# A change to a kernel

A Trainium2 kernel in raw Bass. Each change is traced through the code before it is run; then its result is given, and at the end why.

## The inputs

From the reference program:

~~~python
kernel_name = 'mk_vit_tower_d1_tok_img4096_r4_0de3b4'
~~~

The reference program's inputs, by name, type and shape:

~~~text
x: float32 [64, 128, 64, 2]
L0_tok_log_dt: float32 [128]
L0_tok_B: float32 [128, 64, 2]
L0_tok_inv_A_real: float32 [128, 64]
L0_tok_A_imag: float32 [128, 64]
L0_attn_wq: float32 [1024, 1024]
L0_attn_wk: float32 [256, 1024]
L0_attn_wv: float32 [256, 1024]
L0_attn_wo: float32 [1024, 1024]
L0_ffn_W_base: float32 [1024, 1024]
L0_ffn_b_base: float32 [1024]
L0_ffn_lora_A: float32 [16, 8, 1024]
L0_ffn_lora_B: float32 [16, 1024, 8]
L0_ffn_router_W: float32 [16, 1024]
L0_ffn_router_b: float32 [16]
L0_ffn_domain_prior: float32 [16]
L0_ffn_active: int32 [4]
~~~

## The kernel

This version passes the check below. Parts that the changes do not touch are left out, as marked.

~~~python
import math
from contextlib import ExitStack
import concourse.bass as bass
import numpy as np
from concourse import mybir
P = 128
ALU = mybir.AluOpType
ACT = mybir.ActivationFunctionType
AX_X = mybir.AxisListType.X
F32 = mybir.dt.float32
F16 = mybir.dt.float16
I32 = mybir.dt.int32
CB, T, NS, D = 64, 128, 64, 1024
L0 = 256
L1 = D // L0
CH = 8
NCH = T // CH
HQ, HKV, HD = 32, 8, 32
GR = HQ // HKV
KC = D // P
NQKV = (HQ + 2 * HKV) * HD
NQ, NO = NQKV // P, D // P
NE, NA, R = 16, 4, 8
AR = NA * R + NA
ROUND = 12582912.0
TURN = 6.2831850
XS = 512.0
LSHIFT = 2.0 ** -20
EPS = 1e-5
NEG = -3e38
SCALING = 2.0
C_ID, C_Q, C_L0, C_MASK, C_COS, C_SIN, C_E = 0, 128, 129, 385, 513, 545, 577
C_DR = C_E + 1
C_OWN = C_DR + R
C_ONE = C_OWN + 1
C_ALL = C_ONE + 1
def constants():
# ... lines 38 to 41 left out
    c[:, C_MASK:C_MASK + T] = np.where(np.arange(T)[None, :] <= np.arange(T)[:, None], 0.0, NEG)
    inv = (1.0 / np.float32(10000.0) ** (np.arange(0, HD, 2, dtype=np.float32) / HD)).astype(np.float32)
    ang = (np.arange(T, dtype=np.float32)[:, None] * inv[None, :]).astype(np.float32)
    cos, sin = np.cos(ang.astype(np.float64)), np.sin(ang.astype(np.float64))
    c[:, C_COS:C_COS + HD] = np.concatenate([cos, cos], 1).astype(np.float32) * LSHIFT
    c[:, C_SIN:C_SIN + HD] = np.concatenate([-sin, sin], 1).astype(np.float32) * LSHIFT
    c[0:NE, C_E] = np.arange(NE)
    c[:, C_DR:C_DR + R] = (np.arange(P)[:, None] % R) == np.arange(R)[None, :]
# ... lines 50 to 52 left out
def token_kernel(nc, sem, x, log_dt, b_re_im, inv_a, a_imag, const, ident, w, tok_h):
    with ExitStack() as ctx:
        def sb(name, shape, dt=F32):
            return ctx.enter_context(nc.sbuf_tensor(name, shape, dt))
        def pb(name, shape, dt=F32):
            return ctx.enter_context(nc.psum_tensor(name, shape, dt))
# ... lines 59 to 77 left out
        NT = 2 * L1 + 2
# ... lines 79 to 91 left out
        kout = ctx.enter_context(nc.sbuf_tensor("kout", [P, 2, 4, 2, L0], F32, side="right"))
# ... lines 93 to 103 left out
        s_tt = sem("tables_turned")
        s_tev = sem("tables_copied")
        s_tabc = sem("chunk_tables")
        s_swap = sem("x_swapped")
# ... lines 108 to 112 left out
        s_sin = sem("sine_ready")
        s_v = sem("v_ready")
        s_c2 = sem("second_c_copied")
        s_z1 = sem("z_first")
        s_z2 = sem("z_second")
        s_z = sem("z_ready")
        s_kp = sem("k_in_psum")
        s_part = sem("maxima_of_parts")
        s_kev = sem("k_copied")
        x_v = x.rearrange("c (j e) n r -> e c j (n r)", e=2)
        out_v = tok_h.rearrange("c h (q e l) -> e c h q l", e=2, l=L0)
        def chunks(eng, body):
            body(-1, 1)
            body(0, 0)
            body(1, 1)
            with eng.Fori(1, NCH // 2 - 2) as pair:
                body(pair * 2, 0)
                body(pair * 2 + 1, 1)
            for ch in range(NCH - 4, NCH):
                body(ch, ch % 2)
        def exists(ch):
            return not isinstance(ch, int) or 0 <= ch < NCH
        def by_step(c):
            return c.unsqueeze(2).to_broadcast([P, CH, L1, CB])
        def by_column(row, r):
            return tabc[:, r, row:row + L1].rearrange("p m h -> p h m").unsqueeze(3).to_broadcast([P, CH, L1, CB])
        block = ctx.enter_context(nc.Block())
        @block.sync
        def _(sp):
            sp.dma_start(const[:, :], ident).then_inc(s_tabin, 16)
            sp.dma_start(ldt[:, :], log_dt.rearrange("(h a) -> h a", a=1)).then_inc(s_tabin, 16)
            sp.dma_start(iar[:, :], inv_a).then_inc(s_tabin, 16)
            sp.dma_start(aim[:, :], a_imag).then_inc(s_tabin, 16)
            sp.dma_start(bri[:, :, :], b_re_im).then_inc(s_tabin, 16)
            def load_x(ch, r):
                for e in range(2):
                    sp.dma_start(xc[e * CB:(e + 1) * CB, r],
                                 x_v[e, :, bass.ds(ch * (CH // 2), CH // 2), :]).then_inc(s_xin[r], 16)
            load_x(0, 0)
            load_x(1, 1)
            at = 0
            for name in ("wq", "wk", "wv"):
                n = w[name].shape[0] // P
                sp.dma_start(w["raw_a"][:, at:at + n], w[name].rearrange("(i p) k -> p i k", p=P)).then_inc(w["qkv_in"], 16)
                at += n
            for h in range(HQ):
                at = h // 16 * 512 + h % GR * P + h // GR % 4 * HD
                sp.dma_start(w["raw_b"][:, :, at:at + HD],
                             w["wo"].rearrange("(i p) k -> p i k", p=P)[:, :, h * HD:(h + 1) * HD]).then_inc(w["wo_in"], 16)
            def body(ch, r):
                if not exists(ch):
                    return
                if exists(ch + 2):
                    sp.wait_ge(s_ct, ch + 1)
                    load_x(ch + 2, r)
                for g in range(CH // 4):
                    sp.wait_ge(s_kev, ch * CH + g * 4 + 4)
                    for e in range(2):
                        sp.dma_start(out_v[e, :, bass.ds(ch * CH + g * 4, 4)],
                                     kout[e * CB:(e + 1) * CB, g % 2]).then_inc(s_kst[g % 2], 16)
            chunks(sp, body)
        @block.gpsimd
        def _(pool):
            def swap(ch, r):
                pool.wait_ge(s_xin[r], (ch - r) * 16 + 32)
                if exists(ch - 2):
                    pool.wait_ge(s_ct, ch - 1)
                for a in range(2):
                    ins = nc.gpsimd.tensor_tensor(xs[:, r, :, :, a], xc[:, r, :, :, 1 - a],
                                                  const[:, C_ONE:C_ONE + 1].unsqueeze(1).to_broadcast([P, CH // 2, NS]), ALU.mult)
                ins.then_inc(s_swap, 1)
            def body(ch, r):
                if not exists(ch):
                    pool.wait_ge(s_tabin, 80)
                    swap(0, 0)
                    swap(1, 1)
                if not exists(ch + 1):
                    return
                nxt = 1 - r
                pool.wait_ge(s_c2, ch + 2)
                pool.wait_ge(s_tabc, ch + 2)
                if exists(ch):
                    pool.wait_ge(s_z, ch + 1)
                nc.gpsimd.tensor_tensor(z2[:, :], by_step(c2[:, :, :]), by_column(L1, nxt), ALU.mult).then_inc(s_z2, 1)
                pool.wait_ge(s_z2, ch + 2)
                pool.wait_ge(s_z1, ch + 2)
                nc.gpsimd.tensor_tensor(z[:, nxt], z[:, nxt], z2[:, :], ALU.add).then_inc(s_z, 1)
                if exists(ch) and exists(ch + 2):
                    swap(ch + 2, r)
# ... lines 202 to 206 left out
        def _(act):
            def step(ins):
                ins.then_inc(s_at, 1)
# ... lines 210 to 221 left out
            for i in range(2):
                nc.scalar.activation(tab[:, i * half:(i + 1) * half, :],
                                     tps[i][:, :, :, :].rearrange("p r a b -> p (r a b)")[:, 0:half * P]
                                     .rearrange("p (a b) -> p a b", b=P), ACT.Copy).then_inc(s_tev, 1)
            def body(ch, r):
                def decay(nxt):
                    act.wait_ge(s_tabc, ch + 2)
                    if exists(ch - 1):
                        act.wait_ge(s_kp, ch * CH)
                    for h in range(CH):
                        ins = nc.scalar.activation(v[:, nxt, h], const[:, C_L0:C_L0 + L0], ACT.Exp,
                                                   scale=tabc[:, nxt, NT - 2, h:h + 1])
                    ins.then_inc(s_e, 1)
                def sine(nxt):
                    act.wait_ge(s_f, ch + 2)
                    nc.scalar.activation(u[:, nxt], u[:, nxt], ACT.Sin, scale=TURN).then_inc(s_sin, 1)
                def copies(h0, h1):
                    for h in range(h0, h1):
                        act.wait_ge(s_kp, ch * CH + h + 1)
                        if h % 4 == 0 and (not isinstance(ch, int) or ch >= 1):
                            act.wait_ge(s_kst[h // 4 % 2], ch * 32)
                        nc.scalar.activation(kout[:, h // 4 % 2, h % 4], kps[h % 4][:, :, :], ACT.Copy).then_inc(s_kev, 1)
                parts = (decay, sine) if r else (sine, decay)
                if exists(ch + 1):
                    act.wait_ge(s_ct, ch + 2)
                    if exists(ch):
                        act.wait_ge(s_z2, ch + 1)
                    nc.scalar.activation(c2[:, :, :], ct2[:, 1 - r], ACT.Copy).then_inc(s_c2, 1)
                    parts[0](1 - r)
                if exists(ch):
                    copies(0, 3)
                if exists(ch + 1):
                    parts[1](1 - r)
                if exists(ch):
                    copies(3, CH)
            chunks(act, body)
        @block.vector
        def _(dve):
            n = [0]
            def step(ins):
                n[0] += 1
                ins.then_inc(s_dt, 1)
                dve.wait_ge(s_dt, n[0])
            V = nc.vector
            TS, TT, STT = V.tensor_scalar, V.tensor_tensor, V.scalar_tensor_tensor
# ... lines 267 to 311 left out
            step(TT(mix[:, 1], g0i, wim[:, :], ALU.mult))
            step(TT(gre[:, 1:L1], mix[:, 0], mix[:, 1], ALU.subtract))
            step(TT(mix[:, 2], g0r, wim[:, :], ALU.mult))
            step(TT(mix[:, 3], g0i, wre[:, :], ALU.mult))
            step(TT(gim[:, 1:L1], mix[:, 2], mix[:, 3], ALU.add))
            step(V.tensor_copy(tab_c[:, 0, 0:L1], gre[:, :]))
            step(TS(tab_c[:, 1, 0:L1], gre[:, :], -1.0, None, ALU.mult))
            step(TS(tab_c[:, 0, L1:2 * L1], gim[:, :], -1.0, None, ALU.mult))
            step(TS(tab_c[:, 1, L1:2 * L1], gim[:, :], -1.0, None, ALU.mult))
            step(V.tensor_copy(tab_c[:, 0, NT - 2], re[:, :]))
            step(V.tensor_copy(tab_c[:, 1, NT - 2], re[:, :]))
            V.tensor_copy(tab_c[:, 1, NT - 1], tab_c[:, 0, NT - 1]).then_inc(s_tabh, 1)
            dve.wait_ge(s_tev, 2)
            def body(ch, r):
                nxt = 1 - r
                if exists(ch + 1):
                    if exists(ch - 1):
                        dve.wait_ge(s_e, ch)
                        dve.wait_ge(s_z2, ch)
                    V.tensor_copy(tabc[:, nxt], tab[:, :, bass.ds((ch + 1) * CH, CH)]).then_inc(s_tabc, 1)
                    dve.wait_ge(s_tabc, ch + 2)
                    for h in range(CH):
                        ins = TS(u[:, nxt, h], const[:, C_L0:C_L0 + L0], tabc[:, nxt, NT - 1, h:h + 1],
                                 const[:, C_Q:C_Q + 1], ALU.mult, ALU.add)
                    ins.then_inc(s_u, 1)
                    dve.wait_ge(s_u, ch + 2)
                    TS(k[:, :], u[:, nxt], ROUND, -ROUND, ALU.add, ALU.add).then_inc(s_k, 1)
                    dve.wait_ge(s_k, ch + 2)
                    TT(u[:, nxt], u[:, nxt], k[:, :], ALU.subtract).then_inc(s_f, 1)
                if exists(ch):
                    dve.wait_ge(s_e, ch + 1)
                    dve.wait_ge(s_sin, ch + 1)
                    TT(v[:, r], v[:, r], u[:, r], ALU.mult).then_inc(s_v, 1)
                if exists(ch + 1):
                    dve.wait_ge(s_ct, ch + 2)
                    if exists(ch - 1):
                        dve.wait_ge(s_kp, ch * CH)
                    TT(z[:, nxt], by_step(ct1[:, nxt]), by_column(0, nxt), ALU.mult).then_inc(s_z1, 1)
                if exists(ch):
                    for i, (raw, come, all_in) in enumerate(((w["raw_a"], w["qkv_in"], 48), (w["raw_b"], w["wo_in"], 16 * HQ))):
                        if not isinstance(ch, int) or ch < 2:
                            dve.wait_ge(come, all_in)
                        n_part = raw.shape[1] * D // NCH
                        V.tensor_reduce(part_max[:, i, bass.ds(ch, 1)],
                                        raw[:, :, :].rearrange("p i k -> p (i k)")[:, bass.ds(ch * n_part, n_part)],
                                        AX_X, ALU.max, apply_absolute_value=True).then_inc(s_part, 1)
            chunks(dve, body)
            dve.wait_ge(s_part, 2 * NCH)
            for i in range(2):
                V.tensor_reduce(w["mx"][:, i:i + 1], part_max[:, i], AX_X, ALU.max).then_inc(w["s_mx"], 1)
        @block.tensor
        def _(pe):
            idt = const[:, C_ID:C_ID + P]
            pe.wait_ge(s_tabh, 1)
            for i in range(NT):
                half = NT // 2
                ps = tps[i // half][:, :, :, :].rearrange("p r a b -> p (r a b)")
                ins = nc.tensor.transpose(ps[:, i % half * P:(i % half + 1) * P], tab_h[:, i], idt)
                if i % half == half - 1:
                    ins.then_inc(s_tt, 1)
            pe.wait_ge(s_tev, 2)
            def turn_c(ch, r):
                pe.wait_ge(s_swap, ch + 1)
                if exists(ch - 2):
                    pe.wait_ge(s_z1, ch - 1)
                    pe.wait_ge(s_c2, ch - 1)
                for j in range(CH // 2):
                    for src, dst in ((xc, ct1), (xs, ct2)):
                        ins = nc.tensor.transpose(dst[:, r, 2 * j:2 * j + 2].rearrange("p a b -> p (a b)"),
                                                  src[:, r, j], idt)
                ins.then_inc(s_ct, 1)
            def body(ch, r):
                if exists(ch):
                    pe.wait_ge(s_z, ch + 1)
                    pe.wait_ge(s_v, ch + 1)
                    for h in range(CH):
                        if h >= 4 or exists(ch - 1):
                            pe.wait_ge(s_kev, ch * CH + (h - 3))
                        for q in range(2):
                            ins = nc.tensor.matmul(kps[h % 4][:, q], z[:, r, h, 2 * q:2 * q + 2].rearrange("p a b -> p (a b)"),
                                                   v[:, r, h], start=True, stop=True)
                        ins.then_inc(s_kp, 1)
                    if exists(ch + 2):
                        turn_c(ch + 2, r)
                else:
                    turn_c(0, 0)
                    turn_c(1, 1)
            chunks(pe, body)
S_QKV, S_O, S_B, S_AR, S_LB, U_SC, U_O, U_B, U_AR, U_L, P_QKV, P_O, P_B, P_AR, P_LB, N_SCALES = range(16)
def prepare_weights(nc, sem, w, keep):
    with ExitStack() as ctx:
        def sb(name, shape, dt=F32):
            return ctx.enter_context(nc.sbuf_tensor(name, shape, dt))
        def pb(name, shape, dt=F32):
            return ctx.enter_context(nc.psum_tensor(name, shape, dt))
        const, id16, scal, minus_half = keep["const"], keep["id16"], keep["scal"], keep["minus_half"]
        raw_a, raw_b = w["raw_a"], w["raw_b"]
        spare = keep["b_lo"][:, :, :].rearrange("p c n -> p (c n)").bitcast(F32).rearrange("p (i n) -> p i n", i=4)
        la, rw, lbt = spare[:, 0], spare[0:NE, 1], spare[:, 2]
# ... lines 411 to 423 left out
        ps_p = pb("ps_p", [P, 2, NA])
        s_in = [w["qkv_in"], w["wo_in"], sem("w_base_loaded"), sem("lora_b_loaded")]
        s_small = sem("small_weights_loaded")
        s_hot = sem("one_hots_step")
# ... lines 428 to 440 left out
        for i in range(NQ):
            for a in range(2):
                jobs.append((raw_a, i, a, "qkv"))
        for i in range(NO):
            for a in range(2):
                jobs.append((raw_b, i, a, "o"))
        for i in range(NO):
            for a in range(2):
                jobs.append((raw_a, i, a, "b"))
        TENSOR = {"qkv": 0, "o": 1, "b": 2}
        J_HOT, J_AR, J_LB, J_PICK, J_END = 14, 16, 2 * NQ, 2 * NQ + 6, 2 * NQ + 2 * NO
        block = ctx.enter_context(nc.Block())
        @block.sync
        def _(sp):
# ... lines 455 to 462 left out
            for c in range(KC):
                sp.dma_start(lb[:, c], w["lora_b"][:, c * P:(c + 1) * P, :].rearrange("e o r -> o e r")).then_inc(s_in[3], 16)
            half = NO // 2
            for i in range(2):
                sp.wait_ge(s_wt, 2 * half * (i + 1))
                sp.dma_start(raw_a[:, i * half:(i + 1) * half],
                             w["wb"][i * half * P:(i + 1) * half * P].rearrange("(i p) k -> p i k", p=P)).then_inc(s_in[2], 16)
        @block.gpsimd
        def _(pool):
            nc.gpsimd.memset(minus_half[:, :], -0.5)
            nc.gpsimd.memset(keep["shift"][:, :], LSHIFT).then_inc(s_cst, 1)
            pool.wait_ge(s_lmx, 1)
            nc.gpsimd.partition_all_reduce(mxa[:, 2:3], mx[:, 2:3], P, bass.bass_isa.ReduceOp.max).then_inc(s_all, 1)
            pool.wait_ge(s_lmx, 3)
            nc.gpsimd.partition_all_reduce(mxa[:, 3:5], mx[:, 3:5], P, bass.bass_isa.ReduceOp.max).then_inc(s_all, 1)
        @block.scalar
        def _(act):
            nc.scalar.activation(id16[:, :], const[:, C_ID:C_ID + P], ACT.Copy).then_inc(s_cst, 1)
            def high(j):
                raw, i, a, name = jobs[j]
                if i == 0 and a == 0:
                    act.wait_ge(s_scal[TENSOR[name]], 1)
                act.wait_ge(s_wt, j + 1)
                nc.scalar.activation(keep[name + "_hi"][:, 4 * a:4 * a + 4, i * P:(i + 1) * P], ring[j % 4][:, :, :],
                                     ACT.Copy, scale=scal[:, S_QKV + TENSOR[name]:S_QKV + TENSOR[name] + 1]).then_inc(s_whi, 1)
            for j in range(J_LB):
                high(j)
# ... lines 490 to 504 left out
        def _(dve):
            V = nc.vector
            TS, TT, STT = V.tensor_scalar, V.tensor_tensor, V.scalar_tensor_tensor
            n = [0]
            k = [0]
            def scale_step(ins):
                n[0] += 1
                ins.then_inc(s_sc, 1)
                dve.wait_ge(s_sc, n[0])
            def hot_step(ins):
                k[0] += 1
                ins.then_inc(s_hot, 1)
                dve.wait_ge(s_hot, k[0])
            def absmax(col, src):
                V.tensor_reduce(mx[:, col:col + 1], src, mybir.AxisListType.XY, ALU.max,
                                apply_absolute_value=True).then_inc(s_lmx, 1)
            def powers(c0, c1):
                m, p, s = mxa[:, c0:c1], scal[:, P_QKV + c0:P_QKV + c1], scal[:, c0:c1]
                scale_step(TS(m, m, 2.0 ** -20, None, ALU.max))
                scale_step(TS(p.bitcast(I32), m.bitcast(I32), 0x7F800000, None, ALU.bitwise_and))
                scale_step(TS(s.bitcast(I32), p.bitcast(I32), -1.0, float((127 + 14 + 127) << 23), ALU.mult, ALU.add))
            def col(i):
                return scal[:, i:i + 1]
            def low(j):
                raw, i, a, name = jobs[j]
                dve.wait_ge(s_whi, j + 1)
                cut = (slice(None), slice(4 * a, 4 * a + 4), slice(i * P, (i + 1) * P))
                STT(keep[name + "_lo"][cut], ring[j % 4][:, :, :], col(S_QKV + TENSOR[name]), keep[name + "_hi"][cut],
                    ALU.mult, ALU.subtract).then_inc(s_wlo, 1)
            dve.wait_ge(s_all, 1)
            powers(0, 1)
            scale_step(TT(col(U_SC), col(P_QKV), col(P_QKV), ALU.mult))
            TS(col(U_SC), col(U_SC), -1.0 / math.sqrt(HD) / 64.0, None, ALU.mult).then_inc(s_scal[0], 1)
            for j in range(J_HOT):
                low(j)
# ... lines 540 to 549 left out
            for j in range(J_HOT, 2 * NQ):
                low(j)
            powers(1, 2)
            STT(col(U_O), col(P_QKV), 2.0 ** -17, col(P_O), ALU.mult, ALU.mult).then_inc(s_scal[1], 1)
            dve.wait_ge(s_ps, 1)
            TS(prs[:, :], ps_p[:, 0], 1e-12, None, ALU.add).then_inc(s_pr, 1)
            for j in range(2 * NQ, J_LB + 2):
                low(j)
            dve.wait_ge(s_in[2], 32)
            absmax(2, raw_a[:, 0:NO, :])
            for j in range(J_LB + 2, J_PICK):
                low(j)
            dve.wait_ge(s_ps, 3)
            absmax(3, ps_ar[:, :, :])
            absmax(4, ps_b[:, :, :])
            for j in range(J_PICK, J_END):
                low(j)
            dve.wait_ge(s_all, 3)
            powers(2, 3)
            TS(col(U_B), col(P_B), 2.0 ** -14 / XS, None, ALU.mult).then_inc(s_scal[2], 1)
            powers(3, 5)
            scale_step(TS(col(U_AR), col(P_AR), 2.0 ** -14 / XS, None, ALU.mult))
            STT(col(U_L), col(P_AR), SCALING * 2.0 ** -17, col(P_LB), ALU.mult, ALU.mult).then_inc(s_scal[3], 1)
            dve.wait_ge(s_pr, 2)
            TT(keep["lp"][:, :], prs[:, :], ps_p[:, 1], ALU.add)
            dve.wait_ge(s_lbt, 4)
            for i in (1, 3):
                rows = slice(32 * i, 32 * i + 32)
                STT(keep["lbs"][rows, :], ps_b[rows].rearrange("p a b -> p (a b)"), scal[rows, S_LB:S_LB + 1],
                    keep["lbs"][rows, :], ALU.mult, ALU.subtract)
            STT(keep["ar_lo"][:, :, :], ps_ar[:, :, :], col(S_AR), keep["ar_hi"][:, :, :], ALU.mult, ALU.subtract)
            for j in range(J_END, len(jobs)):
                low(j)
        @block.tensor
        def _(pe):
            idt = const[:, C_ID:C_ID + P]
            def turn(j):
                raw, i, a, name = jobs[j]
                if i == 0 and a == 0:
                    pe.wait_ge(s_in[TENSOR[name]], {"qkv": 48, "o": 16 * HQ, "b": 32}[name])
                if j >= 4:
                    pe.wait_ge(s_wlo, j - 3)
                for c in range(4):
                    ins = nc.tensor.transpose(ring[j % 4][:, c], raw[:, i, (4 * a + c) * P:(4 * a + c + 1) * P], idt)
                ins.then_inc(s_wt, 1)
            for j in range(J_AR):
                turn(j)
            pe.wait_ge(s_sel, 1)
            for i in range(2):
                ins = nc.tensor.matmul(ps_p[:, i], prw[:, i], hot[:, :], start=True, stop=True)
            ins.then_inc(s_ps, 1)
            for c in range(KC):
                turn(J_AR + c)
                nc.tensor.matmul(ps_ar[:, c, 0:NA * R], la[:, c * P:(c + 1) * P],
                                 sel[:, 0].rearrange("p a r -> p (a r)"), start=True, stop=True)
                ins = nc.tensor.matmul(ps_ar[:, c, NA * R:AR], rw[:, c * P:(c + 1) * P], hot[:, :], start=True, stop=True)
            ins.then_inc(s_ps, 1)
            pe.wait_ge(s_in[3], 16 * KC)
            for c in range(KC):
                ins = nc.tensor.transpose(ps_b[:, c // 4, c % 4 * P:(c % 4 + 1) * P], lb[:, c].rearrange("p e r -> p (e r)"), idt)
            ins.then_inc(s_lbt, 1)
            for j in range(J_LB, J_PICK):
                turn(j)
            pe.wait_ge(s_lbt, 2)
            for i in range(2):
                ins = nc.tensor.matmul(ps_b[:, i], sel[:, :, :, :].rearrange("p i a r -> p (i a r)"),
                                       lbt[:, i * 512:(i + 1) * 512], start=True, stop=True)
            ins.then_inc(s_ps, 1)
            for j in range(J_PICK, len(jobs)):
                turn(j)
def tower(nc, sem, tok_h, keep, out):
    with ExitStack() as ctx:
        def sb(name, shape, dt=F32):
            return ctx.enter_context(nc.sbuf_tensor(name, shape, dt))
        def pb(name, shape, dt=F32):
            return ctx.enter_context(nc.psum_tensor(name, shape, dt))
        const, id16, scal, minus_half, shift = (keep[k] for k in ("const", "id16", "scal", "minus_half", "shift"))
        hin = sb("hin", [P, D])
        stats1 = sb("stats1", [P, 2, 6])
# ... lines 629 to 633 left out
        xt_lo = sb("xt_lo", [P, KC, P], F16)
        rope_a = sb("rope_a", [P, 2, 16, HD])
        rope_b = sb("rope_b", [P, 2, 16, HD])
        heads = sb("heads", [P, 5, 8, P], F16)
        stack = sb("stack", [P, 5, 8, P], F16)
        v_next = sb("v_next", [P, HKV * HD])
        v_cur = sb("v_cur", [P, HKV * HD])
        marks = sb("marks", [P, 4])
        masked = sb("masked", [P, 2, GR, T])
        negmax = sb("negmax", [P, 2, GR])
        probs = sb("probs", [P, 2, GR, T])
        sums = sb("sums", [P, 2, GR])
        rsum = sb("rsum", [P, 2, GR])
        probs_t = sb("probs_t", [P, 4, GR * T])
        at_hi = sb("at_hi", [P, 2, GR, T], F16)
        at_lo = sb("at_lo", [P, 2, GR, T], F16)
        hres = sb("hres", [P, D])
        r = sb("r", [P, D])
# ... lines 652 to 666 left out
        zt = sb("zt", [P, P], F16)
        score = [pb(f"score{i}", [P, GR, T]) for i in range(2)]
        turned = pb("turned", [P, GR, T])
        pv = pb("pv", [P, GR, T])
        bank_a = [pb(f"bank_a{i}", [P, 512]) for i in range(2)]
        bank_b = [pb(f"bank_b{i}", [P, 512]) for i in range(2)]
        s_score = sem("scores")
        s_turn = sem("probs_turned")
# ... lines 675 to 685 left out
        s_exp = sem("probs_ready")
        s_tev = sem("turned_probs_copied")
        s_ahi = sem("attention_high")
        s_vev = sem("v_copied")
        s_hhi = sem("heads_high")
# ... lines 691 to 693 left out
        s_lexp = sem("router_exp")
        s_zev = sem("turned_z_copied")
        s_max = sem("maxima_ready")
        s_rec = sem("sums_inverted")
        s_alo = sem("attention_low")
        s_rope = sem("rope_products")
        s_heads = sem("heads_ready")
# ... lines 701 to 714 left out
        s_rope2 = sem("rope_added")
        s_v = sem("v_taken")
        s_rstd1 = sem("rstd1")
        s_rstd2 = sem("rstd2")
# ... lines 719 to 722 left out
        MADE = {"k": 1, 0: 2, 1: 3, 2: 4, 3: 5}
        TURNED = {0: 1, 1: 2, "k": 3, 2: 4, 3: 5}
        def turns(eng, turn):
            for b in range(-2, 3):
                turn(b, b >= 0, b >= -1, True, b >= 1, b >= 2)
            with eng.Fori(3, CB - 2) as b:
                turn(b, True, True, True, True, True)
            for b in range(CB - 2, CB + 2):
                turn(b, b < CB, b < CB - 1, False, b <= CB, True)
        def some(n):
            return not isinstance(n, int) or n > 0
        def await_(eng, s, n):
            if some(n):
                eng.wait_ge(s, n)
        block = ctx.enter_context(nc.Block())
        @block.sync
        def _(sp):
            def turn(b, attention, qkv, norm, rest, finish):
                if norm:
                    await_(sp, s_xn, b + 2)
                    sp.dma_start(hin[:, :], tok_h[bass.ds(b + 2, 1)].rearrange("o t k -> (o t) k")).then_inc(s_hin, 16)
                if finish:
                    sp.wait_ge(s_lev, (b - 1) * 2)
                    sp.dma_start(out[bass.ds(b - 2, 1)].rearrange("o t k -> (o t) k"), r[:, :]).then_inc(s_out, 16)
                if attention:
                    await_(sp, s_wev, b * 2)
                    sp.dma_start(hres[:, :], tok_h[bass.ds(b, 1)].rearrange("o t k -> (o t) k")).then_inc(s_hres, 16)
            turns(sp, turn)
            sp.wait_ge(s_out, CB * 16)
        @block.gpsimd
        def _(pool):
            def turn(b, attention, qkv, norm, rest, finish):
                def normalise(u):
                    pool.wait_ge(s_rec, b * 8 + (u + 1))
                    pool.wait_ge(s_exp, b * 8 + (u + 1))
                    p = probs[:, u % 2]
                    nc.gpsimd.tensor_tensor(p, p, rsum[:, u % 2].unsqueeze(2).to_broadcast([P, GR, T]),
                                            ALU.mult).then_inc(s_norm, 1)
                def rope(j):
                    n, a, hs = b + 1, j % 2, 8 if j == 0 else 16
                    pool.wait_ge(s_rope, n * 3 + (j + 1))
                    nc.gpsimd.tensor_tensor(rope_a[:, a, 0:hs], rope_a[:, a, 0:hs], rope_b[:, a, 0:hs],
                                            ALU.add).then_inc(s_rope2, 1)
                if attention:
                    normalise(0)
                if norm:
                    pool.wait_ge(s_bn1, (b + 2) * 4 + 4)
                    nc.gpsimd.tensor_tensor(rstd1[:, :], var1[:, :], minus_half[:, :], ALU.pow).then_inc(s_rstd1, 1)
                if attention:
                    pool.wait_ge(s_vev, b + 1)
                    await_(pool, s_pv, b * 2)
                    nc.gpsimd.tensor_tensor(v_cur[:, :], v_next[:, :], shift[:, :].to_broadcast([P, HKV * HD]),
                                            ALU.mult).then_inc(s_v, 1)
                    normalise(1)
                    normalise(2)
                if qkv:
                    rope(0)
                if attention:
                    normalise(3)
                if rest:
                    pool.wait_ge(s_bn2, b * 4)
                    nc.gpsimd.tensor_tensor(rstd2[:, :], var2[:, :], minus_half[:, :], ALU.pow).then_inc(s_rstd2, 1)
                if attention:
                    normalise(4)
                if qkv:
                    rope(1)
                if attention:
                    normalise(5)
                if qkv:
                    rope(2)
                if attention:
                    normalise(6)
                if rest:
                    pool.wait_ge(s_yn, b)
                    nc.gpsimd.tensor_tensor(r[:, :], r[:, :], keep["bias"][:, :], ALU.add).then_inc(s_bias, 1)
                if attention:
                    normalise(7)
            turns(pool, turn)
        @block.scalar
        def _(act):
            A = nc.scalar.activation
            def turn(b, attention, qkv, norm, rest, finish):
                n, m, p = b + 1, b + 2, b - 1
                def exps(u):
                    act.wait_ge(s_max, b * 8 + (u + 1))
                    if u >= 2 or some(b):
                        act.wait_ge(s_turn, b * 8 + (u - 1))
                        act.wait_ge(s_rec, b * 8 + (u - 1))
                    for g in range(GR):
                        ins = A(probs[:, u % 2, g], masked[:, u % 2, g], ACT.Exp, bias=negmax[:, u % 2, g:g + 1],
                                scale=-1.0, accum_out=sums[:, u % 2, g:g + 1])
                    ins.then_inc(s_exp, 1)
                def copy_turned(c, u):
                    act.wait_ge(s_turn, c * 8 + (u + 1))
                    if u >= 4 or some(c):
                        act.wait_ge(s_pv, c * 2 + u // 4)
                    A(probs_t[:, u % 4], turned[:, :, :].rearrange("p g t -> p (g t)"), ACT.Copy).then_inc(s_tev, 1)
                def attention_high(c, a):
                    act.wait_ge(s_pv, c * 2 + (a + 1))
                    await_(act, s_w, c * 2)
                    A(at_hi[:, a], pv[:, :, :], ACT.Copy).then_inc(s_ahi, 1)
                def heads_high(c):
                    job = 0 if c == "k" else c // 2 + 1
                    act.wait_ge(s_rope2, n * 3 + (job + 1))
                    if some(n):
                        act.wait_ge(s_st, n * 5 - (5 - TURNED[c]))
                    if c == "k":
                        src = rope_a[:, 0, 0:8].unsqueeze(2).to_broadcast([P, 8, 2, HD])
                        dst = heads[:, 4].rearrange("p h (s w d) -> p h s w d", s=2, w=2)[:, :, :, 0]
                    else:
                        src = rope_a[:, job % 2, c % 2 * 8:c % 2 * 8 + 8].unsqueeze(2).to_broadcast([P, 8, 2, HD])
                        dst = heads[:, c, :, 0:2 * HD].rearrange("p h (s d) -> p h s d", s=2)
                    A(dst, src, ACT.Copy).then_inc(s_hhi, 1)
                def copy_stack(of, c):
                    at = 4 if c == "k" else c
                    act.wait_ge(s_st, of * 5 + TURNED[c])
                    if some(of):
                        act.wait_ge(s_score, of * 8 - (8 - min(2 * at + 2, 8)))
                    A(stack[:, at], bank_a[0 if c == 2 else 1][:, :].bitcast(F16).rearrange("p (h t) -> p h t", t=T),
                      ACT.Copy).then_inc(s_sev, 1)
                def high(dst, bank, i, ready, count, free, used, done):
                    act.wait_ge(ready, count + (i + 1))
                    await_(act, free, used)
                    A(dst[:, 4 * i:4 * i + 4], bank[:, :].rearrange("p (c t) -> p c t", c=4), ACT.Copy).then_inc(done, 1)
                def x_high(i):
                    high(xt_hi, bank_a[0], i, s_xt, m * 2, s_q, m * 2, s_xhi)
                def y_high(i):
                    high(yt_hi, bank_b[i], i, s_yt, p * 2, s_ff, p * 2, s_yhi)
# ... lines 851 to 862 left out
                if qkv:
                    act.wait_ge(s_kv, n + 1)
                    await_(act, s_v, n)
                    A(v_next[:, :], bank_a[0][:, HKV * HD:2 * HKV * HD], ACT.Copy).then_inc(s_vev, 1)
                if attention:
                    exps(2)
# ... lines 869 to 908 left out
                if rest:
                    act.wait_ge(s_zt, b)
                    await_(act, s_lo, p * 2)
                    A(zt[:, :], pv[:, 0, 0:P // 2].bitcast(F16), ACT.Copy).then_inc(s_zev, 1)
            turns(act, turn)
        @block.vector
        def _(dve):
            V = nc.vector
            TS, TT, STT = V.tensor_scalar, V.tensor_tensor, V.scalar_tensor_tensor
            def col(i):
                return scal[:, i:i + 1]
            def turn(b, attention, qkv, norm, rest, finish):
                n, m, p, f = b + 1, b + 2, b - 1, b - 2
                def maxima(u):
                    dve.wait_ge(s_score, b * 8 + (u + 1))
                    if u >= 2 or some(b):
                        dve.wait_ge(s_exp, b * 8 + (u - 1))
                    V.memset(marks[:, u % 2:u % 2 + 1], 0.0)
                    for g in range(GR):
                        ins = V.tensor_tensor_reduce(masked[:, u % 2, g], score[u % 2][:, g], const[:, C_MASK:C_MASK + T],
                                                     col(U_SC), 3e38, ALU.add, ALU.min, negmax[:, u % 2, g:g + 1])
                    ins.then_inc(s_max, 1)
                def invert(u):
                    dve.wait_ge(s_exp, b * 8 + (u + 1))
                    if u >= 2 or some(b):
                        dve.wait_ge(s_norm, b * 8 + (u - 1))
                    V.reciprocal(rsum[:, u % 2], sums[:, u % 2]).then_inc(s_rec, 1)
                def attention_low(c, a):
                    dve.wait_ge(s_ahi, c * 2 + (a + 1))
                    await_(dve, s_w, c * 2)
                    TT(at_lo[:, a], pv[:, :, :], at_hi[:, a], ALU.subtract).then_inc(s_alo, 1)
                def rope(j):
                    if j == 0:
# ... lines 942 to 946 left out
                    a = j % 2
                    if j == 2 or some(n):
                        done = n * 5 + (1 if j == 2 else 0)
                        dve.wait_ge(s_hhi, done)
                        dve.wait_ge(s_heads, done)
                    src = src.rearrange("p (h d) -> p h d", d=HD)
                    half = HD // 2
                    cos = const[:, C_COS:C_COS + HD].unsqueeze(1).to_broadcast([P, hs, HD])
                    TT(rope_a[:, a, 0:hs], src, cos, ALU.mult)
                    for lo, hi in ((0, half), (half, 0)):
# ... lines 957 to 959 left out
                def heads_low(c):
                    dve.wait_ge(s_hhi, n * 5 + MADE[c])
                    if c == "k":
                        at, full = 4, rope_a[:, 0, 0:8]
                        dst = heads[:, 4].rearrange("p h (s w d) -> p h s w d", s=2, w=2)[:, :, :, 1]
                    else:
                        at, full = c, rope_a[:, (c // 2 + 1) % 2, c % 2 * 8:c % 2 * 8 + 8]
                        dst = heads[:, c, :, 2 * HD:4 * HD].rearrange("p h (s d) -> p h s d", s=2)
                    hi = heads[:, at, :, 0:HD].unsqueeze(2).to_broadcast([P, 8, 2, HD])
                    TT(dst, full.unsqueeze(2).to_broadcast([P, 8, 2, HD]), hi, ALU.subtract).then_inc(s_heads, 1)
                def norm_stats(src, stats, mv, var, mark, s_bn, c, last):
                    for i in range(2):
                        if last is not None:
                            last(i)
                        V.bn_stats(stats[:, i], src[:, i * 512:(i + 1) * 512]).then_inc(s_bn, 1)
                    dve.wait_ge(s_bn, c * 4 + 2)
                    V.memset(mark, 0.0)
                    V.bn_aggr(mv[:, :], stats[:, :, :].rearrange("p a b -> p (a b)")).then_inc(s_bn, 1)
                    dve.wait_ge(s_bn, c * 4 + 3)
                    TS(var[:, :], mv[:, 1:2], EPS, 1.0 / (XS * XS), ALU.add, ALU.mult).then_inc(s_bn, 1)
                def low(dst, hi, bank, i, s_hi, count, done):
                    dve.wait_ge(s_hi, count + (i + 1))
                    TT(dst[:, 4 * i:4 * i + 4], bank[:, :].rearrange("p (c t) -> p c t", c=4), hi[:, 4 * i:4 * i + 4],
                       ALU.subtract).then_inc(done, 1)
                def add_wo(i):
                    dve.wait_ge(s_w, p * 2 + (i + 1))
                    if i == 0:
                        dve.wait_ge(s_hres, b * 16)
                        await_(dve, s_out, p * 16)
                    cut = slice(i * 512, (i + 1) * 512)
                    STT(r[:, cut], bank_b[1 - i][:, :], col(U_O), hres[:, cut], ALU.mult, ALU.add).then_inc(s_wev, 1)
                    dve.wait_ge(s_wev, p * 2 + (i + 1))
                def add_out(i, bank, scale, ready, before, count, done):
                    dve.wait_ge(ready, f * 2 + (i + 1))
                    dve.wait_ge(before, count)
                    cut = slice(i * 512, (i + 1) * 512)
                    STT(r[:, cut], bank[:, :], col(scale), r[:, cut], ALU.mult, ALU.add).then_inc(done, 1)
# ... lines 997 to 1011 left out
                if norm:
                    dve.wait_ge(s_rstd1, m + 1)
                    await_(dve, s_xt, m * 2)
                    TS(xn[:, :], hin[:, :], mv1[:, 0:1], rstd1[:, 0:1], ALU.subtract, ALU.mult).then_inc(s_xn, 1)
                if attention:
# ... lines 1017 to 1039 left out
                if rest:
                    dve.wait_ge(s_rstd2, b)
                    await_(dve, s_yt, p * 2)
                    TS(yn[:, :], r[:, :], mv2[:, 0:1], rstd2[:, 0:1], ALU.subtract, ALU.mult).then_inc(s_yn, 1)
                if attention:
# ... lines 1045 to 1061 left out
                if rest:
                    dve.wait_ge(s_ar, b)
                    STT(logit[:, :], bank_b[0][:, NA * R:AR], col(U_AR), keep["lp"][:, :], ALU.mult, ALU.add).then_inc(s_zd, 1)
                    dve.wait_ge(s_zd, p * 4 + 1)
                    V.tensor_reduce(lmax[:, :], logit[:, :], AX_X, ALU.max, negate=True).then_inc(s_lmax, 1)
                if attention:
                    invert(6)
                if rest:
# ... lines 1070 to 1076 left out
                    dve.wait_ge(s_z, b)
                    await_(dve, s_zt, p)
                    zb = za[:, :].unsqueeze(1).to_broadcast([P, 2, NA * R])
                    V.tensor_copy(zs[:, 0], zb).then_inc(s_zd, 1)
                    dve.wait_ge(s_zd, p * 4 + 4)
                    TT(zs[:, 1], zb, zs[:, 0], ALU.subtract).then_inc(s_zs, 1)
                if norm:
                    low(xt_lo, xt_hi, bank_a[0], 0, s_xhi, m * 2, s_xlo)
                if attention:
                    maxima(7)
                if qkv:
                    heads_low(2)
                    heads_low(3)
                if attention:
                    invert(7)
                if norm:
                    low(xt_lo, xt_hi, bank_a[0], 1, s_xhi, m * 2, s_xlo)
            turns(dve, turn)
        @block.tensor
        def _(pe):
            MM = nc.tensor.matmul
            idt = const[:, C_ID:C_ID + P]
            def turn(b, attention, qkv, norm, rest, finish):
                n, m, p, f = b + 1, b + 2, b - 1, b - 2
                def scores(u):
                    if u in (0, 4, 6):
                        pe.wait_ge(s_sev, b * 5 + {0: TURNED["k"], 4: TURNED[2], 6: TURNED[3]}[u])
                    if u >= 2 or some(b):
                        pe.wait_ge(s_max, b * 8 + (u - 1))
                    for g in range(GR):
                        h = u * GR + g
                        ins = MM(score[u % 2][:, g], stack[:, h // 8, h % 8], stack[:, 4, u], start=True, stop=True)
                    ins.then_inc(s_score, 1)
                def turn_probs(c, u):
                    pe.wait_ge(s_norm, c * 8 + (u + 1))
                    if u > 0 or some(c):
                        pe.wait_ge(s_tev, c * 8 + u)
                    for g in range(GR):
                        ins = nc.tensor.transpose(turned[:, g], probs[:, u % 2, g], idt)
                    ins.then_inc(s_turn, 1)
                def attend(c, a):
                    pe.wait_ge(s_tev, c * 8 + (4 * a + 4))
                    pe.wait_ge(s_v, c + 1)
                    if a == 1 or some(c):
                        pe.wait_ge(s_ahi, c * 2 + a)
                        pe.wait_ge(s_alo, c * 2 + a)
                    if a == 1:
                        await_(pe, s_zev, c)
                    for k in range(4):
                        ins = MM(pv[32 * k:32 * k + 32].rearrange("p g t -> p (g t)"),
                                 v_cur[:, (4 * a + k) * HD:(4 * a + k + 1) * HD], probs_t[:, k],
                                 start=True, stop=True, tile_position=(0, 32 * k))
                    ins.then_inc(s_pv, 1)
                def dense(bank, lhs, name, cols, part, done):
                    hi, lo = keep[name + "_hi"], keep[name + "_lo"]
                    for c in range(4 * part, 4 * part + 4):
                        for i, (x, w) in enumerate(((lhs[0], hi), (lhs[0], lo), (lhs[1], hi))):
                            ins = MM(bank, x(c), w[:, c, cols], start=(c == 0 and i == 0), stop=(c == KC - 1 and i == 2))
                    if part == 1:
                        ins.then_inc(done, 1)
                def by_chunk(t):
                    return lambda c: t[:, c]
                xt = (by_chunk(xt_hi), by_chunk(xt_lo))
                yt = (by_chunk(yt_hi), by_chunk(yt_lo))
                at = tuple((lambda t: lambda c: t[:, c // 4, c % 4])(t) for t in (at_hi, at_lo))
                def kv(part):
                    if part == 0:
                        pe.wait_ge(s_xhi, n * 2 + 2)
                        pe.wait_ge(s_xlo, n * 2 + 2)
                        if some(n):
                            pe.wait_ge(s_sev, b * 5 + TURNED[2])
                    dense(bank_a[0][:, :], xt, "qkv", slice(1024, 1536), part, s_kv)
                def q(j, part):
                    if j == 0 and part == 0:
                        await_(pe, s_sev, n * 5)
                    elif part == 0:
                        pe.wait_ge(s_rope, n * 3 + 1)
                        pe.wait_ge(s_vev, n + 1)
                    dense(bank_a[1 - j][:, :], xt, "qkv", slice(j * 512, (j + 1) * 512), part, s_q)
                def wo(j, part):
                    if j == 0 and part == 0:
                        pe.wait_ge(s_ahi, p * 2 + 2)
                        pe.wait_ge(s_alo, p * 2 + 2)
                    if part == 0 and some(p):
                        pe.wait_ge(s_lev, p * 2 - (1 - j))
                    dense(bank_b[1 - j][:, :], at, "o", slice(j * 512, (j + 1) * 512), part, s_w)
                def turn_heads(of, c, free):
                    pe.wait_ge(s_heads, of * 5 + MADE[c])
                    for s, count in free:
                        pe.wait_ge(s, count)
                    bank = bank_a[0 if c == 2 else 1][:, :].bitcast(F16)
                    for h in range(8):
                        ins = nc.tensor.transpose(bank[:, h * T:(h + 1) * T], heads[:, 4 if c == "k" else c, h], id16[:, :])
                    ins.then_inc(s_st, 1)
                def turn_norm(src, bank, i, done):
                    for c in range(4):
                        ins = nc.tensor.transpose(bank[:, c * T:(c + 1) * T], src[:, (4 * i + c) * P:(4 * i + c + 1) * P], idt)
                    ins.then_inc(done, 1)
                def ffn(j, part):
                    dense(bank_b[1 - j][:, :], yt, "b", slice(j * 512, (j + 1) * 512), part, s_ff)
                def lora(j):
                    pe.wait_ge(s_fev, f * 2 + (j + 1))
                    MM(bank_b[1 - j][:, :], zt[:, :], keep["lbs"][:, j * 512:(j + 1) * 512],
                       start=True, stop=True).then_inc(s_lo, 1)
                if attention:
                    scores(0)
                if finish:
                    pe.wait_ge(s_z, f + 1)
                    ffn(1, 0)
                    pe.wait_ge(s_zev, f + 1)
                    lora(0)
                if attention:
# ... lines 1189 to 1208 left out
                if rest:
                    wo(0, 0)
                if attention:
                    turn_probs(b, 1)
                if rest:
                    wo(0, 1)
                if attention:
                    scores(3)
                if rest:
                    wo(1, 0)
                if attention:
                    turn_probs(b, 2)
                if rest:
                    wo(1, 1)
                if attention:
                    scores(4)
# ... lines 1225 to 1275 left out
                if rest:
                    pe.wait_ge(s_zs, b)
                    used = b * 2 + 1 if attention else b * 2
                    pe.wait_ge(s_ahi, used)
                    pe.wait_ge(s_alo, used)
                    nc.tensor.transpose(pv[:, 0, 0:P // 2].bitcast(F16), zs[:, :, :, :].rearrange("p a b c -> p (a b c)"),
                                        id16[:, :]).then_inc(s_zt, 1)
            turns(pe, turn)
def vit_tower_kernel(nc, x, log_dt, b_re_im, inv_a, a_imag, wq, wk, wv, wo, wb, b_base, lora_a, lora_b,
                     router_w, router_b, prior, active, const_in, out):
    tok_h = nc.dram_tensor("tok_h", [CB, T, D], F32).ap()
    with ExitStack() as ctx:
        def sem(name):
            return ctx.enter_context(nc.semaphore(name))
        def sb(name, shape, dt=F32):
            return ctx.enter_context(nc.sbuf_tensor(name, shape, dt))
        const = sb("const", [P, C_ALL])
        raw_scope = ctx.enter_context(ExitStack())
        raw_a = raw_scope.enter_context(nc.sbuf_tensor("raw_a", [P, NQ, D], F32, side="right"))
        raw_b = raw_scope.enter_context(nc.sbuf_tensor("raw_b", [P, NO, D], F32, side="right"))
        weights = {"wq": wq, "wk": wk, "wv": wv, "wo": wo, "wb": wb, "b_base": b_base, "lora_a": lora_a,
                   "lora_b": lora_b, "router_w": router_w, "router_b": router_b, "prior": prior, "active": active,
                   "raw_a": raw_a, "raw_b": raw_b, "qkv_in": sem("qkv_loaded"), "wo_in": sem("wo_loaded"),
# ... lines 1299 to 1311 left out
_INS = ['x', 'L0_tok_log_dt', 'L0_tok_B', 'L0_tok_inv_A_real', 'L0_tok_A_imag', 'L0_attn_wq', 'L0_attn_wk', 'L0_attn_wv',
        'L0_attn_wo', 'L0_ffn_W_base', 'L0_ffn_b_base', 'L0_ffn_lora_A', 'L0_ffn_lora_B', 'L0_ffn_router_W',
        'L0_ffn_router_b', 'L0_ffn_domain_prior', 'L0_ffn_active']
def kernel(**inputs):
# ... lines 1316 to 1321 left out
    for name in _INS:
        a = _np.ascontiguousarray(inputs[name])
        arrays[f"in_{name}_dram"] = a
        args.append(nc.dram_tensor(f"in_{name}_dram", a.shape, _mybir.dt.from_np(a.dtype), kind="ExternalInput").ap())
    arrays["constants_dram"] = constants()
    args.append(nc.dram_tensor("constants_dram", (P, C_ALL), F32, kind="ExternalInput").ap())
    args.append(nc.dram_tensor("out_0_dram", (CB, T, D), F32, kind="ExternalOutput").ap())
# ... lines 1329 to 1332 left out
~~~

## The check

Each version is built for the chip and then run in the instruction-level simulator with its race detector on. The run must end, and the outputs must be finite and agree with the reference within bounds. A version can fail by a data race, a semaphore race, a deadlock, NaN or inf, wrong values, a read of memory that it has not written, or a refusal by the build. The simulator fills memory that was never written with NaN and refuses most reads of bytes that still belong to an earlier tile.

## Change 1, to the kernel above

~~~diff
--- before.py
+++ after.py
@@ -155,10 +155,7 @@
                 n = w[name].shape[0] // P
                 sp.dma_start(w["raw_a"][:, at:at + n], w[name].rearrange("(i p) k -> p i k", p=P)).then_inc(w["qkv_in"], 16)
                 at += n
-            for h in range(HQ):
-                at = h // 16 * 512 + h % GR * P + h // GR % 4 * HD
-                sp.dma_start(w["raw_b"][:, :, at:at + HD],
-                             w["wo"].rearrange("(i p) k -> p i k", p=P)[:, :, h * HD:(h + 1) * HD]).then_inc(w["wo_in"], 16)
+            sp.dma_start(w["raw_b"][:, :, :], w["wo"].rearrange("(i p) k -> p i k", p=P)).then_inc(w["wo_in"], 16)
             def body(ch, r):
                 if not exists(ch):
                     return
@@ -348,7 +345,7 @@
                         dve.wait_ge(s_kp, ch * CH)
                     TT(z[:, nxt], by_step(ct1[:, nxt]), by_column(0, nxt), ALU.mult).then_inc(s_z1, 1)
                 if exists(ch):
-                    for i, (raw, come, all_in) in enumerate(((w["raw_a"], w["qkv_in"], 48), (w["raw_b"], w["wo_in"], 16 * HQ))):
+                    for i, (raw, come, all_in) in enumerate(((w["raw_a"], w["qkv_in"], 48), (w["raw_b"], w["wo_in"], 16))):
                         if not isinstance(ch, int) or ch < 2:
                             dve.wait_ge(come, all_in)
                         n_part = raw.shape[1] * D // NCH
@@ -586,7 +583,7 @@
             def turn(j):
                 raw, i, a, name = jobs[j]
                 if i == 0 and a == 0:
-                    pe.wait_ge(s_in[TENSOR[name]], {"qkv": 48, "o": 16 * HQ, "b": 32}[name])
+                    pe.wait_ge(s_in[TENSOR[name]], {"qkv": 48, "o": 16, "b": 32}[name])
                 if j >= 4:
                     pe.wait_ge(s_wlo, j - 3)
                 for c in range(4):
@@ -1123,9 +1120,9 @@
                     if a == 1:
                         await_(pe, s_zev, c)
                     for k in range(4):
-                        ins = MM(pv[32 * k:32 * k + 32].rearrange("p g t -> p (g t)"),
-                                 v_cur[:, (4 * a + k) * HD:(4 * a + k + 1) * HD], probs_t[:, k],
-                                 start=True, stop=True, tile_position=(0, 32 * k))
+                        for g in range(GR):
+                            ins = MM(pv[g * HD:(g + 1) * HD, k], v_cur[:, (4 * a + k) * HD:(4 * a + k + 1) * HD],
+                                     probs_t[:, k, g * T:(g + 1) * T], start=True, stop=True, tile_position=(0, g * HD))
                     ins.then_inc(s_pv, 1)
                 def dense(bank, lhs, name, cols, part, done):
                     hi, lo = keep[name + "_hi"], keep[name + "_lo"]
~~~

### Trace

1. The hunks in order.
 - Sync queue, token kernel: 32 DMAs per head into `raw_b[:, :, at:at+HD]` become one DMA over `raw_b[:, :, :]`. The columns lose their permutation, and `wo_in` ends at 16 instead of 512.
 - Vector body, token kernel: the wait value on `wo_in` goes from `16 * HQ` to 16.
 - Tensor `turn(j)` in `prepare_weights`: the value for "o" goes from `16 * HQ` to 16.
 - `attend(c, a)`: four matmuls of N=512 into partitions 32k become sixteen of N=128 into `pv[g*HD:(g+1)*HD, k]`, with tile position `(0, g*HD)`. It touches `pv`, `v_cur`, `probs_t` and `s_pv`.

2. The new DMA's shapes. `raw_b` is [128, NO=8, 1024]. `wo` is 1024 rows, and the removed lines sliced its columns up to HQ*HD = 1024, so the rearranged source is [128, 8, 1024]. The shapes match and every byte of `raw_b` is named once. The slowest dims are 128 and 128, so 16 engines share the DMA. Each contiguous run is 4 KiB, with 1024 runs in all, far below the 65,535 descriptors per engine that the Trainium skill's DMA page sets as the limit. Float32 goes to float32, so no cast is needed on the Sync queue.

3. Does any reader see `raw_b` before it lands? The semaphore now receives exactly one increment of 16 from one DMA. A wait for 16 therefore means that every engine's share has landed. Vector at ch = 0 runs `dve.wait_ge(come, all_in)` with 16 before its first reduce of `raw_b`. At ch = 1 and in the Fori trips it waits again, already met. For the last four chunks, which are ints ≥ 2, it does not wait, but the same queue passed the wait at ch = 0. Tensor waits at its first "o" job (i = 0, a = 0) for `s_in[1]`, which is `w["wo_in"]`, at 16. Both printed waits were changed, and neither asks for 512 any longer, so no wait is left that cannot be met. Lines 455-462 and 1299-1311 are left out; no further wait on this semaphore is printed.

4. Semaphore race? With one producer DMA there is no second DMA whose early engine counts could fill the 16. The hazard of a shared semaphore does not arise for `wo_in`; it is weaker here than with 32 DMAs.

5. The maxima. Vector reduces slices of `n_part = 8*1024/16 = 512` elements per partition; 16 chunks cover all 8192. A permutation of columns does not change which values are reduced: the final reduce over `part_max[:, 1]` is the same maximum, so the scale S_O keeps its value.

6. The contraction layout of the weights. `turn` transposes `raw[:, i, (4a+c)*P : ...]` into `ring`, and `high` writes `o_hi[:, 4a:4a+4, i*P:...]`. So chunk C of `o_hi`, partition p, is column C*128 + p of `raw_b`. Now that column is the plain one: head h = (C*128+p)//32 = 4C + p//32, with d = p % 32.
 Before, h = 21 gave at = 512 + 1*128 + 1*32 = 672, i.e. chunk 5, partition 32. Now it sits at 21*32 = 672. This coincides by symmetry, so another head is the better test: h = 6 was at 2*128 + 1*32 = 288 (chunk 2, partition 32) and is now at 192 (chunk 1, partition 64). The weight layout has really moved.

7. Does the attention output move the same way? `wo` reads `t[:, c // 4, c % 4]`, so chunk C takes `at_hi[:, a, C%4]` with a = C//4. `attention_high` copies `pv[:, :, :]` to `at_hi[:, a]` unchanged, and `attention_low` subtracts in the same layout. In the new `attend`, `pv[g*32+d, k, t]` comes from `v_cur` columns of KV head 4a+k and `probs_t[:, k, g*T:(g+1)*T]`.
 `copy_turned(c, u)` fills `probs_t[:, u % 4]` from `turned` as "p (g t)", so slot k holds u = 4a+k and block g holds group member g. `scores` has h = u*GR + g. The head is therefore 4(4a+k)+g.
 Weights: chunk 4a+k, partition 32g+d, is head 4(4a+k)+g. They agree. For h = 6: u = 1, g = 2, so a = 0, k = 1, partition 64, as in step 6. For the last, h = 31: a = 1, k = 3, g = 3, chunk 7, partition 96; column 992 = 7*128 + 96. They agree.

8. Are the matmul operands legal? The stationary operand is `v_cur` [128, 32], the moving one is [128, 128] at unit step, and the output is [32, 128] from partition 32g. K = 128 places the row at 0, and the column tile 32g equals the output's start partition (0, 32, 64, 96), as the Trainium skill's TensorE page demands. `pv` is [128, 4, 128] float32 = 2048 bytes, one bank; index k runs 0 to 3 over a dim of GR = 4, within bounds. Each output is 512 bytes inside that bank.

9. Does `start=True` of k = 1 destroy k = 0 in the same quadrant? Four matmuls now write each quadrant at different columns, each with start. The Trainium skill's PSUM page says that such a matmul clears bits over bank × quadrant and leaves the bytes it does not write readable. Every matmul here is a complete group, start and stop both set, so nothing adds onto an earlier part. All 4 quadrants × 4 column blocks are written, so the copy of the whole `pv` reads no stale element.

10. Do neighbouring tiles collide? All sixteen share row group 0 with the full 128 rows and differ only in column tile. Different column tiles may write one bank on disjoint partitions; the forbidden case is different row tiles, absent here. Consecutive k at the same g write disjoint columns from one engine, and PSUM writes land in issue order.

11. `s_pv` is incremented once, on the last of sixteen: k = 3, g = 3. Matmuls complete in program order, so the increment covers all of them. The counts stay two per item, and users such as `act.wait_ge(s_pv, c * 2 + (a + 1))` are unaffected.

12. Are the waits before `attend` still sufficient? `s_tev >= c*8 + 4a + 4` covers all four `probs_t` slots: 4 at c=0,a=0; 8 at a=1. `s_v >= c+1` covers `v_cur`. For c=0,a=0 there is no old `pv` reader; for a=1 it waits `s_ahi` and `s_alo` at 1; for c=1,a=0 at 2. Reuse of `probs_t` is held by `s_pv` at `c*2 + u//4` in `copy_turned`, and `v_cur` by `await_(pool, s_pv, b * 2)`.
 The transpose of `zs` also writes `pv[:, 0, 0:64]`. Its reader's `s_zev` is awaited in `attend` for a = 1 before any of the sixteen, so the new first write at k = 0 is covered.

13. Weighing. The two layout changes cancel head by head, the counts agree, and the operands fit. The riskiest new access is four starting matmuls per quadrant of the `pv` bank; it closes because each has `start=True, stop=True` on disjoint columns and only bits are cleared. Rounding order in the contraction shifts slightly, which the bounds should absorb. The left-out lines hold no printed sign of another user of the old order. The forecast is that the version passes.

Verdict before the run: it passes the check (chance of passing: 94 in 100).

### Result

The version passed the check.

## Why change 1 passed

A near version failed with a data race:

~~~text
RaceCondition: Single-core race (core 0)
READ(probs_t) without proper synchronization with prior op WRITE(probs_t) which is Activation instruction #400, but this READ is only synchronized with Activation instructions through #395.
Prior Instruction I-2479 : ACT Activation wait:S[probs_turned]>=4 out=[dt.float32@probs_t_set+1536:[[2048, 128], [1, 512]]] in=[dt.float32@turned_set:[[512, 128], [1, 512]], 0, 1, 0] func=ActivationFunctionType.Copy  update:S[turned_probs_copied]++1
[cut]
~~~

From that version to this one:

~~~diff
--- before.py
+++ after.py
@@ -1113,4 +1113,11 @@
                     ins.then_inc(s_turn, 1)
                 def attend(c, a):
+                    pe.wait_ge(s_tev, c * 8 + (4 * a + 4))
+                    pe.wait_ge(s_v, c + 1)
+                    if a == 1 or some(c):
+                        pe.wait_ge(s_ahi, c * 2 + a)
+                        pe.wait_ge(s_alo, c * 2 + a)
+                    if a == 1:
+                        await_(pe, s_zev, c)
                     for k in range(4):
                         for g in range(GR):
~~~

The tensor queue could most easily break in `attend`: sixteen matmuls now read `probs_t` and `v_cur` and overwrite `pv`, and the waits in front of them order them after the other engines' earlier work. `pe.wait_ge(s_tev, c * 8 + (4 * a + 4))` holds the reads until all four slots are copied, 4 for c=0, a=0.

The near version lacks the whole group of waits there. Its message blames a WRITE(probs_t) by an Activation copy waiting `S[probs_turned]>=4` at offset `1536`. Slots are GR*T = 512 elements, so that is slot 3, u=3 of c=0, whose completion is the fourth `s_tev` increment. The unnamed reader is likely a k=3 matmul of `attend(0, 0)`. `turn_probs` waits only `c * 8 + u`, so turning u=3 asks for 3 copies, which fits slot 3 being the unordered one.

The rule comes from the code, the message and the Trainium skill's architecture page: engines run independently and synchronise only through semaphores. The other restored waits (`s_v`, `s_ahi`, `s_alo`, `s_zev`) guard `v_cur` and the `pv` bank; no run shows their absence alone (not run).

The head orders also agree: chunk 4a+k, partition 32g+d is head 4(4a+k)+g on both sides.

On a chip. No chip run of this version is shown, and a pass in the simulator leaves that open.

The trace in hindsight. The forecast was right. Step 12 decided the ordering, with the `s_tev` values 4 and 8 and the `s_ahi`/`s_alo` values; step 7 decided the values, with heads 6 and 31 landing in the same chunk and partition on both sides. Recounted, the numbers of steps 2, 5, 6, 7 and 12 hold (1024 runs, 512 elements, 288 to 192, 992 = 7*128 + 96). No step's conclusion proves false, but two wordings are wrong: the "32 DMAs per head" of step 1 are 32 DMAs, one for each head, and the "row group 0" of step 10 is all four row groups, since K = 128 fills the rows from row 0. Step 3 rested partly on left-out lines, that no other wait on `wo_in` asks for 512; the pass settles that for the simulator. Step 13 rested on a guess that rounding stays in bounds; the pass settles it too. Concurrent column tiles in one bank rest on the skill page, not on the simulator.

To carry over. When a matmul loop is rewritten behind a group of cross-engine waits, list each operand's last writer and the output's last readers, and match each to a wait value for the first item, including the last slot of a ring. When a weight's column permutation is removed, follow several heads through both the weight layout and the activation layout.
